# A change to a kernel

A Trainium2 kernel in raw Bass. Each change is traced through the code before it is run; then its result is given, and at the end why.

## The inputs

The reference program's inputs, by name, type and shape:

~~~text
L0_attn_x: float32 [2, 2048, 256]
L0_attn_W_aiv: float32 [256, 3072]
L0_attn_decay_bias: float32 [1024]
L0_attn_W_mix: float32 [1024, 256]
L0_attn_b_mix: float32 [256]
L0_ffn_router_DE: float32 [256, 8]
L0_ffn_w_in_shared_FD: float32 [512, 256]
L0_ffn_w_out_shared_DF: float32 [256, 512]
L0_ffn_w_swiglu_FD: float32 [512, 256]
L0_ffn_w_in_eDF: float32 [8, 256, 512]
L0_ffn_w_swiglu_eDF: float32 [8, 256, 512]
L0_ffn_w_out_eFD: float32 [8, 512, 256]
L0_c: float32 [2, 256]
L0_wmod: float32 [256, 1536]
L1_attn_Wq: float32 [256, 256]
L1_attn_Wk: float32 [64, 256]
L1_attn_Wv: float32 [64, 256]
L1_attn_Wo: float32 [256, 256]
L1_ffn_wqkv: float32 [2, 256, 1536]
L1_ffn_q_scale: float32 [2, 64]
L1_ffn_k_scale: float32 [2, 64]
L1_ffn_wo: float32 [2, 512, 256]
L1_ffn_ln_g: float32 [2, 256]
L1_ffn_ln_b: float32 [2, 256]
L1_ffn_w1: float32 [2, 256, 1364]
L1_ffn_b1: float32 [2, 1364]
L1_ffn_w2: float32 [2, 682, 256]
L1_ffn_b2: float32 [2, 256]
L1_c: float32 [2, 256]
L1_wmod: float32 [256, 1536]
~~~

## The kernel

This version passes the check below. Parts that the changes do not touch are left out, as marked.

~~~python
from contextlib import ExitStack
import numpy as np
import concourse.bass as bass
from concourse import mybir
F32 = mybir.dt.float32
F32R = mybir.dt.float32r
BF16 = mybir.dt.bfloat16
U32 = mybir.dt.uint32
I32 = mybir.dt.int32
ALU = mybir.AluOpType
ACT = mybir.ActivationFunctionType
AX_X = mybir.AxisListType.X
P = 128
D = 256
KD = D // P
NB = 2
SEQ = 2048
TPB = SEQ // P
NT = NB * TPB
BLK = 512
TB = BLK // P
NBLK = SEQ // BLK
EPS = 1e-5
MODS = ("shift_a", "scale_a", "gate_a", "shift_b", "scale_b", "gate_b")
SHIFT_A, SCALE_A, GATE_A, SHIFT_B, SCALE_B, GATE_B = range(6)
LN_SET = "natural_log_exp_and_others"
REC = 1024
NG = REC // P
# ... lines 29 to 31 left out
HALF = BLK // 2
# ... lines 33 to 37 left out
AH = 16
AHD = 16
AKV = 4
AG = AH // AKV
DEPTH = 2
LH = 8
LHD = 64
INNER = LH * LHD
KI = INNER // P
HID = 682
KH = -(-HID // P)
# ... lines 49 to 53 left out
FIRST_UNITS = NB * 4
SS_SCALE = 2.0 ** 20
SS_LOG = float(10 * np.log(2.0))
EXP = 8
FF = 512
KF = FF // P
CHOICES = 2
REGION = NB * SEQ + P
# ... lines 62 to 66 left out
class Pool:
    def __init__(self, nc, ctx, name, sems_until=None):
        self.nc, self.ctx, self.name = nc, ctx, name
        self.sems = []
        self.lifetime = sems_until or ctx
    def sb(self, name, shape, dt=F32):
        return self.ctx.enter_context(self.nc.sbuf_tensor(f"sb_{self.name}_{name}", shape, dt))
    def ps(self, name, shape, dt=F32):
        return self.ctx.enter_context(self.nc.psum_tensor(f"ps_{self.name}_{name}", shape, dt))
    def sem(self, name):
        self.sems.append(self.lifetime.enter_context(self.nc.semaphore(f"{self.name}_{name}")))
        return self.sems[-1]
    def clear_behind(self, pool):
        for sem in self.sems:
            pool.sem_clear(sem)
    def release(self):
        self.lifetime.close()
class BlockNorm:
    def __init__(self, m, keep, halves, scale, shift, banks=1, sems=None):
        self.banks = banks
        self.nc, self.keep, self.halves, self.scale, self.shift = m.nc, keep, halves, scale, shift
# ... lines 88 to 99 left out
    def normalise(self, dve, it, j=None):
        self.statistics(dve, it, j)
        for b in range(NB):
            self.scale_rows(dve, it, b, j)
    def statistics(self, dve, it, j=None):
        nc = self.nc
        j = it if j is None else j
        for b in range(NB):
            for t in range(TB):
                parts = self.halves(b, t, j)
                for k, part in enumerate(parts):
                    i = nc.vector.bn_stats(self.stats[:, b, t, k], part)
            i.then_inc(self.s_st, 1)
        dve.wait_ge(self.s_st, it * NB + NB)
        nc.vector.memset(self.settle[:], 0.0)
        for b in range(NB):
            for t in range(TB):
                i = nc.vector.bn_aggr(self.mv[:, b, t], self.stats[:, b, t, 0:len(self.halves(b, t, j))])
            i.then_inc(self.s_mv, 1)
# ... lines 119 to 129 left out
    def scale_rows(self, dve, it, b, j=None, ahead=False):
        nc = self.nc
        j = it if j is None else j
        dve.wait_ge(self.s_rstd, it * NB + b + 1)
        dve.wait_ge(self.s_mv, it * NB + b + 1)
        nc.vector.scalar_tensor_tensor(out=self.nmr[:, b], in0=self.mv[:, b, :, 0], scalar=-1.0,
                                       in1=self.rstd[:, b], op0=ALU.mult, op1=ALU.mult).then_inc(self.s_nmr, 1)
        dve.wait_ge(self.s_nmr, it * NB + b + 1)
        if ahead:
            dve.wait_ge(self.s_tr, ((it - 1) * NB + b + 1) * KD)
        for t in range(TB):
            parts = self.halves(b, t, j)
            w = D // len(parts)
            for k, part in enumerate(parts):
                i = nc.vector.tensor_scalar(self.xn[b][:, t, k * w:(k + 1) * w], part, self.rstd[:, b, t:t + 1],
                                            self.nmr[:, b, t:t + 1], ALU.mult, ALU.add)
        i.then_inc(self.s_xn, 1)
    def inverse_deviation(self, act, it):
        nc = self.nc
        for b in range(NB):
            act.wait_ge(self.s_mv, it * NB + b + 1)
            nc.scalar.activation(self.lnv[:, b], self.mv[:, b, :, 1], ACT.Ln,
                                 bias=self.keep["eps"][:, 0:1]).then_inc(self.s_ln, 1)
            act.wait_ge(self.s_ln, it * NB + b + 1)
            nc.scalar.activation(self.rstd[:, b], self.lnv[:, b], ACT.Exp, scale=-0.5).then_inc(self.s_rstd, 1)
    def turn(self, pe, it, b, k, bank, first=False):
# ... lines 156 to 180 left out
def gated_recurrence(nc, a, keep):
    x, modf, ident = keep["x"], keep["modf"], keep["ident"]
    XPARTS = ((0, 1), (1, 2), (2, 4), (4, 8))
    with ExitStack() as ctx:
# ... lines 185 to 189 left out
        rows = m.sb("rows", [NB, 4, D])
# ... lines 191 to 196 left out
        gate = m.sb("gate", [P, KD * NB])
        gbias = m.sb("gbias", [P, KD * NB])
        oT = m.sb("oT", [P, KD, HALF])
# ... lines 200 to 227 left out
        pso = m.ps("pso", [P, KD, HALF])
        pst = m.ps("pst", [P, BLK])
        s_w, s_wm, s_bm = m.sem("w_in"), m.sem("wmix_in"), m.sem("bmix_in")
        (s_init, s_gated, s_st, s_mv, s_ln, s_rstd, s_nmr, s_xn, s_tr, s_hT, s_oT, s_back) = (
            m.sem(n) for n in "init gated stats mv lnv rstd nmr xn tr hT oT back".split())
        (s_p, s_v, s_e, s_ec, s_u, s_l, s_lu, s_a, s_te, s_cum, s_rv, s_q, s_q2, s_ez, s_wt) = (
            m.sem(n) for n in "p v e ec u l lu a tend cum rv q q2 ez wt".split())
        s_tab, s_old, s_state, s_new, s_inc, s_mix, s_x = (
            m.sem(n) for n in "tables old state new inc mix xadd".split())
# ... lines 237 to 243 left out
        GROUPS = NB * NBLK
        US = GROUPS * NG
        TABLES = 6
        GUARDS = 4
# ... lines 248 to 252 left out
        with nc.Block() as block:
# ... lines 254 to 303 left out
            def _(act):
# ... lines 305 to 387 left out
                chunk_decays(US - 1)
# ... lines 389 to 394 stand in the diff
                    for n, (lo, hi) in enumerate(XPARTS):
                        if G == lo:
                            dve.wait_ge(s_xin[n], 16)
                    for t in range(TB):
                        i = nc.vector.bn_stats(stats[:, t], x[:, G * TB + t])
                    i.then_inc(s_st, 1)
                def columns(l, first, params):
                    done = 2 * l + first // SHIFT_B
# ... lines 403 to 408 left out
                def guard(l, q, part):
                    done = (l + part) * (GUARDS + 1)
# ... lines 411 to 435 left out
                def scale_rows(G):
                    dve.wait_ge(s_rstd, G + 1)
                    dve.wait_ge(s_mv, G + 1)
                    nc.vector.scalar_tensor_tensor(out=nmr[:], in0=mv[:, :, 0], scalar=-1.0, in1=rstd[:],
                                                   op0=ALU.mult, op1=ALU.mult).then_inc(s_nmr, 1)
                    dve.wait_ge(s_nmr, G + 1)
                    if G:
                        dve.wait_ge(s_tr, G * KD)
                    for t in range(TB):
                        i = nc.vector.tensor_scalar(xn[:, t], x[:, G * TB + t], rstd[:, t:t + 1], nmr[:, t:t + 1],
                                                    ALU.mult, ALU.add)
                    i.then_inc(s_xn, 1)
# ... lines 448 to 574 left out
                for s in range(US + CPB):
# ... lines 576 to 603 left out
                    if s < US and G + 1 < GROUPS:
# ... lines 605 to 608 left out
                        if g == 2:
                            scale_rows(G + 1)
# ... lines 611 to 616 stand in the diff
            @block.tensor
# ... lines 618 to 716 left out
def experts(nc, a, keep):
    with ExitStack() as ctx:
        m = Pool(nc, ctx, "moe", sems_until=keep["whole"])
        soft = {name: keep["soft"].sem(name) for name in ("before_in", "sorted")}
        t = {
            "w_in": m.sb("w_in", [P, EXP + 1, KD, FF]),
# ... lines 723 to 733 left out
def route_tokens(nc, a, keep, t):
    x, modf, ident = keep["x"], keep["modf"], keep["ident"]
    w_in, w_sw = t["w_in"], t["w_sw"]
    TI = NB * TB
    UF = NB * KF
# ... lines 739 to 747 stand in the diff
        w_out = m.sb("w_out", [P, KF, D])
# ... lines 749 to 753 left out
        before = m.sb("before", [P, P], BF16)
# ... lines 755 to 765 left out
        rows = m.sb("rows", [P, NBLK, TI, 2])
        gate = m.sb("gate", [P, TI, 2])
        gated = m.sb("gated", [P, TI, 2, D])
        act_f = m.sb("act_f", [P, 2, BLK])
        hid = m.sb("hid", [P, 2, KF, BLK])
# ... lines 771 to 783 left out
        pso = m.ps("pso", [P, TB, D])
# ... lines 785 to 794 left out
        with nc.Block() as block:
# ... lines 796 to 810 left out
            def _(pool):
# ... lines 812 to 814 left out
                for it in range(NBLK):
# ... lines 816 to 827 left out
                    for n in range(TI):
                        for c in range(2):
                            pool.indirect_dma_start(t["sorted"], bass.IndirectOffsetOnAxis(ap=rowu[:, n, c:c + 1], axis=0),
                                                    gated[:, n, c], None).then_inc(s_sorted, 16)
                    pool.wait_ge(s_settle, it + 1)
                    if it + 1 < NBLK:
                        for b in range(NB):
                            pool.wait_ge(s_og, it * NB + b + 1)
                            xt = x[:, it * TB + b * TPB:it * TB + b * TPB + TB]
# ... lines 837 to 844 stand in the diff
                    act.wait_ge(s_top, it + 1)
                    nc.scalar.activation(gate[:], top[:, :, 0:2], ACT.Exp, scale=-1.0).then_inc(s_es, 1)
                    for q in range(UF):
                        n = it * UF + q
                        act.wait_ge(s_pair, n + 1)
                        if q >= 2:
                            act.wait_ge(s_hid, n - 1)
# ... lines 852 to 855 left out
                        if ahead and q == UF - 1:
                            for b in range(NB):
                                for k in range(KD):
                                    norm.affine_chunk(act, it + 1, b, k, pst[:])
                for it in range(NBLK):
# ... lines 861 to 867 stand in the diff
                n_table = [0]
# ... lines 869 to 947 left out
                        nc.vector.tensor_tensor(og[:, b], pso[:], keep["gates"][:, 0, b:b + 1].broadcast_to([P, TB, D]),
                                                ALU.mult).then_inc(s_og, 1)
# ... lines 950 to 1042 left out
                    def down(b):
                        pe.wait_ge(s_hid, it * UF + (b + 1) * KF)
                        if b:
                            pe.wait_ge(s_og, it * NB + b)
                        for f in range(KF):
                            if ahead and b:
                                norm.turn(pe, it + 1, f // KD, f % KD, pst[:])
                            for n in range(TB):
                                i = nc.tensor.matmul(pso[:, n], hid[:, b, f, n * P:(n + 1) * P], w_out[:, f],
                                                     start=(f == 0 and n % 2 == 0), stop=(f == KF - 1 and n % 2 == 1),
                                                     skip_group_check=True)
                        i.then_inc(s_out, 1)
# ... lines 1055 to 1067 left out
def run_experts(nc, a, keep, t):
    w_in, w_sw, ident = t["w_in"], t["w_sw"], keep["ident"]
    FIRST, UNROLL = 5, 4
    with ExitStack() as ctx:
        m = Pool(nc, ctx, "exp", sems_until=keep["whole"])
        w_out = m.sb("w_out", [P, EXP + 1, KF, D])
        rows = m.sb("rows", [P, UNROLL, D])
        xT = m.sb("xT", [P, 2, KD, P])
        act_f = m.sb("act_f", [P, 2, FF])
        hid = m.sb("hid", [P, 2, FF])
# ... lines 1078 to 1080 left out
        ps = m.ps("ps", [P, 2, 2, FF])
        psh = m.ps("psh", [P, FF])
# ... lines 1083 to 1089 stand in the diff
            for n in range(1, FIRST):
                step(0, n)
# ... lines 1092 to 1095 left out
            for n in range(FIRST + rounds * UNROLL, XBLOCKS):
                step(0, n)
# ... lines 1098 to 1104 stand in the diff
                    row = sp.value_load(t["block_row"][0:1, bass.ds(base + k, 1)], min_val=0, max_val=LAST_ROW)
                    sp.dma_start(rows[:, k % UNROLL], t["sorted"][bass.ds(row, P)]).then_inc(s_in[k % UNROLL], 16)
                def store(base, k):
# ... lines 1108 to 1116 stand in the diff
                        load(base, k + 3)
                    if k >= 2:
# ... lines 1119 to 1165 left out
            def _(pe):
# ... lines 1167 to 1187 left out
                def down(base, k):
                    e = pe.value_load(t["block_expert"][0:1, bass.ds(base + k, 1)], min_val=0, max_val=EXP)
                    pe.wait_ge(s_hidT, base + k + 1)
                    if k:
                        pe.wait_ge(s_res, base + k)
                    else:
                        pe.wait_ge(s_wo, 16 * (EXP + 1))
                    for f in range(KF):
                        i = nc.tensor.matmul(pso[:, 0:D], hidT[:, k % 2, f * P:(f + 1) * P],
                                             w_out[:, bass.ds(e, 1), f].rearrange("p a f -> p (a f)"),
                                             start=(f == 0), stop=(f == KF - 1))
                    i.then_inc(s_out, 1)
# ... lines 1200 to 1203 left out
                def step(base, k):
# ... lines 1205 to 1208 left out
                    down(base, k - 1)
                pipeline(pe, step)
# ... lines 1211 to 1216 stand in the diff
    RINGS = 3
    TOKENS = 4
    QKV = D + 2 * AKV * AHD
    PLAIN, TURNED = 3, 3
    PARTS = 12
    FIRST_ROWS = 3
    GOT = 4
    with ExitStack() as ctx:
# ... lines 1225 to 1235 left out
        wo = m.sb("wo", [P, AG // 2, D])
        wog = m.sb("wog", [P, NB, AG // 2, D])
        kT = m.sb("kT", [P, NT, P])
# ... lines 1239 to 1244 left out
        raw = m.sb("raw", [P, AG * P])
# ... lines 1246 to 1248 left out
        sums = m.sb("sums", [P, AG * P])
        oT = m.sb("oT", [P, AG, P])
# ... lines 1251 to 1258 left out
        pso = m.ps("pso", [P, 512])
        psm = m.ps("psm", [P, 512])
        (s_w, s_pad, s_wog, s_sum, s_gated, s_in, s_st, s_mv, s_ln, s_rstd, s_nmr, s_xn, s_tr, s_hT, s_proj, s_qtok, s_ktok, s_qp, s_q, s_kp,
         s_k, s_v, s_zero, s_s, s_top, s_tt, s_qm, s_sT, s_e, s_cut, s_pv, s_raw, s_moved, s_logs, s_inv, s_oT, s_packed, s_out, s_x) = (
            m.sem(n) for n in ("w_in pad gated_wo sum gated in stats mv lnv rstd nmr xn tr hT proj qtok ktok qp q kp k v zero scores top topT "
                               "qm scoresT exp cut pv raw sums_moved logs inv oT oT_packed out xadd").split())
        s_lst, s_lmv, s_lln, s_lrstd, s_lnmr, s_lxn, s_lym = (
# ... lines 1266 to 1271 stand in the diff
            return u // TPB, u % TPB
# ... lines 1273 to 1285 left out
        with nc.Block() as block:
            @block.sync
            def _(sp):
                sp.dma_start(wqkv[:], a["att_wqkv"].rearrange("(k p) n -> p k n", p=P)).then_inc(s_w, 16)
                sp.dma_start(wo[:], a["att_wo"].rearrange("(g p) n -> p g n", p=P)).then_inc(s_w, 16)
                sp.dma_start(around[:], a["win_around"]).then_inc(s_w, 16)
# ... lines 1292 to 1294 left out
                def move_sums(u):
# ... lines 1296 to 1306 stand in the diff
                for u in range(NT + 1):
# ... lines 1308 to 1327 left out
                    nc.gpsimd.tensor_tensor(total[:, u % 2], total[:, u % 2], keep["gates"][:, 0, b], ALU.mult
                                            ).then_inc(s_gated, 1)
# ... lines 1330 to 1369 left out
            def _(act):
# ... lines 1371 to 1377 left out
                def normalise(u):
                    act.wait_ge(s_nmr, u + 1)
                    if u >= 2:
                        act.wait_ge(s_tr, u - 1)
                    nc.scalar.activation(xn[:, u % 2], x[:, u], ACT.Identity, scale=rstd[:, u % 2:u % 2 + 1],
                                         bias=nmr[:, u % 2:u % 2 + 1]).then_inc(s_xn, 1)
# ... lines 1384 to 1416 left out
                def copy_output(u):
                    act.wait_ge(s_pv, groups_before(u + 1))
                    if u:
# ... lines 1420 to 1425 stand in the diff
                        act.wait_ge(s_oT, u)
                    nc.scalar.activation(inverse[:], sums[:], ACT.Ln).then_inc(s_logs, 1)
                def invert_sums(u):
                    act.wait_ge(s_logs, u + 1)
                    nc.scalar.activation(inverse[:], inverse[:], ACT.Exp, scale=-1.0).then_inc(s_inv, 1)
                def step(s):
                    for k in range(SLOTS_PER_UNIT):
# ... lines 1433 to 1436 left out
                        if k == 1 and s + 2 < NT:
# ... lines 1438 to 1443 stand in the diff
                            copy_queries(s + 2)
# ... lines 1445 to 1452 left out
                        if k == 6 and s == NT:
# ... lines 1454 to 1459 stand in the diff
                    act.wait_ge(s_lln, 1)
# ... lines 1461 to 1471 left out
            def _(dve):
                def statistics(u):
                    dve.wait_ge(s_in, u + 1)
                    nc.vector.bn_stats(stats[:, u % 2], x[:, u]).then_inc(s_st, 1)
                    dve.wait_ge(s_st, u + 1)
                    if u >= 2:
                        dve.wait_ge(s_ln, u - 1)
                    nc.vector.bn_aggr(mv[:, u % 2], stats[:, u % 2]).then_inc(s_mv, 1)
# ... lines 1480 to 1486 left out
                    nc.vector.tensor_tensor(total[:, u % 2], total[:, u % 2], keep["gates"][:, 0, b], ALU.mult
                                            ).then_inc(s_gated, 1)
# ... lines 1489 to 1508 left out
                def maxima(u, k):
# ... lines 1510 to 1513 left out
                    first, pair = 0 if where(u)[1] else P, n // 2
                    if pair >= 2:
                        dve.wait_ge(s_top, 2 * (pair - 1))
                    for j in range(2):
# ... lines 1518 to 1523 stand in the diff
                        dve.wait_ge(s_out, u)
                    nc.vector.tensor_tensor(oT[:].rearrange("p g n -> p (g n)"), raw[:], inverse[:], ALU.mult).then_inc(s_oT, 1)
                def add_output(u):
                    dve.wait_ge(s_out, u + 1)
                    nc.vector.tensor_tensor(x[:, u], psm[:, 0:D], x[:, u], ALU.add).then_inc(s_x, 1)
                def step(s):
                    for k in range(SLOTS_PER_UNIT):
                        if k == 4 and s + 2 < NT:
                            copy_key_tokens(s + 2)
                        if k == 7 and s + 2 < NT:
# ... lines 1534 to 1539 stand in the diff
                            divide(s - 3)
                        if k == 1 and s + 3 < NT:
                            statistics(s + 3)
# ... lines 1543 to 1564 left out
                nc.vector.memset(ktok[:], 0.0).then_inc(s_pad, 1)
                nc.vector.memset(qtok[:], 0.0).then_inc(s_pad, 1)
                nc.vector.memset(v[:, :, :, 1], 1.0).then_inc(s_pad, 1)
                nc.vector.memset(sums[:], 1.0).then_inc(s_pad, 1)
                dve.wait_ge(s_pad, 4)
                nc.vector.memset(ktok[:, :, :, AHD:AHD + 1], -1.0).then_inc(s_pad, 1)
# ... lines 1571 to 1580 stand in the diff
            @block.tensor
            def _(pe):
# ... lines 1583 to 1650 left out
                def values(u, n):
# ... lines 1652 to 1659 left out
                    for p in range(AKV):
                        c = (p + 2) % 4
                        rows = slice(c * 32, (c + 1) * 32)
# ... lines 1663 to 1665 left out
                    i.then_inc(s_pv, 1)
# ... lines 1667 to 1672 stand in the diff
                    elif u + 2 < NT:
                        pe.wait_ge(s_qm, u + 3)
                    else:
                        pe.wait_ge(s_x, u)
# ... lines 1677 to 1679 left out
                def step(s):
                    for k in range(SLOTS_PER_UNIT):
# ... lines 1682 to 1707 left out
                        if k == 7 and 0 <= s - 1 < NT:
# ... lines 1709 to 1715 stand in the diff
    w, wo, scl, angles, mask, identb = (S[n] for n in ("w", "wo", "scl", "angles", "mask", "identb"))
    L, sem = layer, S["loc"]
    TILES = TPB * NB
    F = L * TILES
    with ExitStack() as ctx:
# ... lines 1721 to 1737 left out
        kT = m.sb("kT", [P, NB, KI, 2, P])
# ... lines 1739 to 1746 left out
        oT = m.sb("oT", [P, INNER])
        psa = m.ps("psa", [P, 3, 512])
        psw = m.ps("psw", [P, 2, 2, 512])
        pso = m.ps("pso", [P, 512])
        s_angles = [sem[f"angles_in{n}"] for n in range(RING)]
        s_carry, s_xs0, norm, I0 = sem["carry"], sem["shifted_first"], S["norm"], L * NBLK
        (s_w, s_k8, s_masks, s_pad, s_st, s_mv, s_ln, s_rstd, s_nmr, s_xn, s_ym, s_in, s_tab, s_hTp, s_hT, s_q,
         s_k, s_v, s_vcp, s_t1, s_t2, s_krot, s_krope, s_rope, s_sq, s_ss, s_ssm, s_lnss, s_rn, s_sc8, s_ksc) = (
            sem[n] for n in ("w_in", "scale_in", "masks_in", "pad", "stats", "mv", "lnv", "rstd", "nmr", "xn", "ymul", "in",
                             "tab", "hTp", "hT", "q", "k", "v", "vcp", "t1", "t2", "krot", "krope", "rope", "sq", "ss", "ssm",
                             "lnss", "rn", "sc8", "ksc"))
# ... lines 1758 to 1769 left out
        with nc.Block() as block:
# ... lines 1771 to 1790 left out
            def _(pool):
# ... lines 1792 to 1813 left out
                def spread_sums(i):
# ... lines 1815 to 1817 left out
                        pool.wait_ge(s_riTp, F + i)
# ... lines 1819 to 1829 stand in the diff
                    if i + 1 < TILES:
# ... lines 1831 to 1837 left out
            def _(act):
# ... lines 1839 to 1846 left out
                def normalise(i):
                    j, b, tile = at(i)
                    n = i - LEAD
                    act.wait_ge(s_nmr, n + 1)
                    if n >= 2:
                        act.wait_ge(s_ym, n - 1)
                    nc.scalar.activation(xn[:, n % 2], x[:, tile], ACT.Identity, scale=rstd[:, n % 2:n % 2 + 1],
                                         bias=nmr[:, n % 2:n % 2 + 1]).then_inc(s_xn, 1)
# ... lines 1855 to 1894 left out
                def copy_sums(i):
# ... lines 1896 to 1902 stand in the diff
                inverse_norms(0)
# ... lines 1904 to 1933 left out
                def statistics(i):
                    j, b, tile = at(i)
                    n = i - LEAD
                    nc.vector.bn_stats(stats[:, n % 2], x[:, tile]).then_inc(s_st, 1)
                    dve.wait_ge(s_st, n + 1)
                    if n >= 2:
                        dve.wait_ge(s_ln, n - 1)
                    nc.vector.bn_aggr(mv[:, n % 2], stats[:, n % 2]).then_inc(s_mv, 1)
# ... lines 1942 to 2064 left out
            def _(pe):
# ... lines 2066 to 2095 left out
                def masks(i):
# ... lines 2097 to 2100 left out
                    for hf in range(2):
                        for i2 in range(2):
                            nc.tensor.matmul(psw[:, hf, i2].rearrange("p (h n) -> p h n", h=2), identb[:],
                                             mask[:, form:form + 1].broadcast_to([P, 2, 2 * P]),
                                             start=True, stop=False, skip_group_check=True)
                def scores(i):
# ... lines 2107 to 2112 stand in the diff
                                hh, r = hf * 4 + h * 2 + i2, i2 * LHD
                                t = nc.tensor.matmul(psw[:, hf, i2, h * 256:(h + 1) * 256], qT[r:r + LHD, b, hh // 2],
                                                     kT[r:r + LHD, b, hh // 2].rearrange("p s n -> p (s n)"), start=False,
# ... lines 2116 to 2187 left out
    sem = S["loc"]
    sp.dma_start(S["w"][:], a["wqkv"][layer].rearrange("(k p) n -> p k n", p=P)).then_inc(sem["w_in"], 16)
    sp.dma_start(S["wo"][:], a["loc_wo"][layer].rearrange("(k p) n -> p k n", p=P)).then_inc(sem["w_in"], 16)
    sp.dma_start(S["scl"][:], a["qk_scale"][layer:layer + 1].broadcast_to([P, 2, LHD])).then_inc(sem["scale_in"], 16)
def load_mlp_weights(sp, a, S, layer):
    full, s_w = (KH - 1) * P, S["mlp"]["w_in"]
# ... lines 2194 to 2198 left out
def gated_mlp(nc, a, keep, S, layer):
    L, x, y, xs_b, sem = layer, keep["x"], S["y"], S["xs_b"], S["mlp"]
    w1, w2, b2, col = (S[n] for n in ("w1", "w2", "b2", "col"))
    LAST = L == DEPTH - 1
    with ExitStack() as ctx:
        m = Pool(nc, ctx, f"mlp{layer}")
# ... lines 2205 to 2223 stand in the diff
            @block.sync
            def _(sp):
                tail = y[:, NB * TPB - 1, P:D]
                sp.dma_start(xs_b[1:P, NB - 1, TPB - 1], tail[0:P - 1]).then_inc(s_xs, 16)
                sp.dma_start(xs_b[0:1, NB - 1, TPB], tail[P - 1:P]).then_inc(s_xs, 16)
                if not LAST:
# ... lines 2230 to 2245 stand in the diff
                        nc.gpsimd.tensor_tensor(yt, x[:, tiles(n)], yt, ALU.add).then_inc(s_fin, 1)
            @block.scalar
            def _(act):
# ... lines 2249 to 2255 left out
                for j in range(NBLK):
                    it, ahead = I0 + j, j + 1 < NBLK
# ... lines 2258 to 2276 left out
            def _(dve):
# ... lines 2278 to 2286 stand in the diff
                for j in range(NBLK):
                    it, ahead = I0 + j, j + 1 < NBLK
                    for q in range(UF):
                        n, f, b = it * UF + q, q % KH, q // KH
                        M = P if f < KH - 1 else HTAIL
                        dve.wait_ge(s_gl, n + 1)
                        c = 2 * KD + f
                        nc.vector.scalar_tensor_tensor(out=hid[0:M, b, f], in0=ps[0:M, q % 2, 0], scalar=col[0:M, c:c + 1],
                                                       in1=gl[0:M, q % 2], op0=ALU.add, op1=ALU.mult).then_inc(s_hid, 1)
                        if LAST and j and q == 1:
                            gate(j * NB - 1)
                        if ahead and q == STATS:
# ... lines 2299 to 2313 stand in the diff
                    for k in range(KD):
                        norm.turn(pe, it, b, k, pst[:, k])
                pe.wait_ge(s_w, (L + 1) * 80)
                for j in range(NBLK):
                    it, ahead = I0 + j, j + 1 < NBLK
                    def up(q):
# ... lines 2320 to 2323 left out
                        if q >= 2:
                            pe.wait_ge(s_hid, n - 1)
# ... lines 2326 to 2328 left out
                        for i2, k in turns:
                            at = i2 * HIGH if f == KH - 1 else 0
# ... lines 2331 to 2347 stand in the diff
                            turn(I0, 1)
                        if q == KH + 1:
# ... lines 2350 to 2355 left out
def attention_buffers(nc, ctx, keep):
    m = Pool(nc, ctx, "stk")
    S = {
# ... lines 2359 to 2364 left out
        "wo": m.sb("wo", [P, KI, D]),
# ... lines 2366 to 2372 left out
def mlp_buffers(keep, S):
    m = S["pool"]
    y = S["y"] = m.sb("y", [P, NT, D])
    xs_b = S["xs_b"] = m.sb("xs_b", [P, NB, TPB + 1, P])
    S["w1"] = m.sb("w1", [P, KD, 2 * HID])
# ... lines 2378 to 2384 stand in the diff
    S["norm"].hold(m, 0)
# ... lines 2386 to 2393 left out
        s_o = m.sem("stored")
# ... lines 2395 to 2399 left out
def build_program(nc, a, stages=(1, 2, 3, 4)):
    with ExitStack() as ctx:
        m = Pool(nc, ctx, "keep")
        keep = {
            "x": m.sb("x", [P, NT, D]),
            "ident": m.sb("ident", [P, P]),
            "modf": m.sb("modf", [P, 2, 6, KD * NB]),
            "gates": m.sb("gates", [P, 3, NB, D]),
# ... lines 2408 to 2412 left out
            "mod_rows": nc.dram_tensor("mod_rows", [DEPTH, NB, ROWS], F32).ap(),
            "results": nc.dram_tensor("expert_results", [XBLOCKS * P, D], F32).ap(),
            "sorted": nc.dram_tensor("sorted_tokens", [(EXP + 1) * REGION, D], F32).ap(),
# ... lines 2416 to 2421 left out
        with nc.Block() as block:
            @block.vector
            def _(dve):
                nc.vector.memset(keep["eps"][:], EPS).then_inc(s_c, 1)
                nc.vector.memset(keep["one"][:], 1.0).then_inc(s_c, 1)
                nc.vector.memset(keep["u_log"][:], U_LOG).then_inc(s_c, 1)
# ... lines 2428 to 2436 stand in the diff
                experts(nc, a, keep)
        if 3 in stages:
            S = attention_buffers(nc, ctx, keep)
# ... lines 2440 to 2465 left out
    wo = np.asarray(inputs["L1_attn_Wo"]).T.reshape(AKV, 2, AG // 2, AHD, D)
# ... lines 2467 to 2479 left out
        part = np.zeros((DEPTH, KH * P), np.float32)
# ... lines 2481 to 2489 left out
    before = np.where(key >= q, 0, far)
    after = np.where(key <= q, 0, far)
# ... lines 2492 to 2520 left out
~~~

## The check

Each version is built for the chip and then run in the instruction-level simulator with its race detector on. The run must end, and the outputs must be finite and agree with the reference within bounds. A version can fail by a data race, a semaphore race, a deadlock, NaN or inf, wrong values, a read of memory that it has not written, or a refusal by the build. The simulator fills memory that was never written with NaN and refuses most reads of bytes that still belong to an earlier tile.

## Change 1, to the kernel above

~~~diff
--- before.py
+++ after.py
@@ -389,6 +389,8 @@
                 copy_rows(1)
                 for n in range((US - NG - 6 + 3) // 4, 2 * GROUPS):
                     mixed(n)
+                    if n == 2 * GROUPS - 2:
+                        keep["route_norm"].inverse_deviation(act, 0)
             @block.vector
             def _(dve):
                 def statistics(G):
@@ -611,6 +613,8 @@
                     if s < US:
                         floors(s)
                 columns(1, SHIFT_A, 2)
+                dve.wait_ge(s_x, 2 * (NBLK + 1))
+                keep["route_norm"].statistics(dve, 0)
                 add_half(2 * GROUPS - 2)
                 guarded_rows(1)
                 add_half(2 * GROUPS - 1)
@@ -739,9 +743,7 @@
     with ExitStack() as ctx:
         m = Pool(nc, ctx, "route", sems_until=ExitStack())
         t["route"] = m
-        norm = BlockNorm(m, keep, lambda b, t, it: [x[:, bass.ds(it * TB + b * TPB + t, 1)]],
-                         lambda b, k: modf[:, 0, SCALE_B, NB * k + b:NB * k + b + 1],
-                         lambda b, k: modf[:, 0, SHIFT_B, NB * k + b:NB * k + b + 1])
+        norm = keep["route_norm"]
         for b in range(NB):
             norm.hold(m, b)
         hT = norm.hT
@@ -837,8 +839,6 @@
                             nc.gpsimd.tensor_tensor(xt, xt, og[:, b], ALU.add).then_inc(s_x, 1)
             @block.scalar
             def _(act):
-                nc.scalar.preload_act_table_set(LN_SET)
-                norm.inverse_deviation(act, 0)
                 norm.affine(act, 0, lambda b, k: ps[:, b, k])
                 def step(it, ahead):
                     nc.scalar.preload_act_table_set(LN_SET)
@@ -861,7 +861,8 @@
                     step(it, it + 1 < NBLK)
             @block.vector
             def _(dve):
-                norm.normalise(dve, 0)
+                for b in range(NB):
+                    norm.scale_rows(dve, 0, b)
                 nc.vector.memset(ones[:], 1.0).then_inc(s_ones, 1)
                 dve.wait_ge(s_w, 16 * 5)
                 nc.vector.tensor_copy(run[:], region[:]).then_inc(s_run, 1)
@@ -1083,7 +1084,7 @@
         pso = m.ps("pso", [P, 512])
         s_turned, s_xT, s_mid, s_sw, s_silu, s_hid, s_hturned, s_hidT, s_out, s_res = (
             m.sem(n) for n in "turned xT mid sw silu hid hturned hidT out res".split())
-        s_wo = m.sem("w_out_in")
+        s_wo = keep["soft"].sem("w_out_in")
         s_in = [m.sem(f"rows_in{n}") for n in range(UNROLL)]
         s_st = [m.sem(f"stored{n}") for n in range(UNROLL)]
         def pipeline(eng, step):
@@ -1098,7 +1099,11 @@
         with nc.Block() as block:
             @block.gpsimd
             def _(pool):
+                for e in range(EXP + 1):
+                    src = a["L0_ffn_w_out_eFD"][e] if e < EXP else a["shared_out"]
+                    pool.dma_start(w_out[:, e], src.rearrange("(k p) d -> p k d", p=P)).then_inc(s_wo, 16)
                 t["route"].clear_behind(pool)
+                keep["layer0"].clear_behind(pool)
             @block.sync
             def _(sp):
                 def load(base, k):
@@ -1108,9 +1113,6 @@
                     sp.dma_start(t["results"][bass.ds((base + k) * P, P)], res[:, k % UNROLL]).then_inc(s_st[k % UNROLL], 16)
                 for n in range(UNROLL):
                     load(0, n)
-                for e in range(EXP + 1):
-                    src = a["L0_ffn_w_out_eFD"][e] if e < EXP else a["shared_out"]
-                    sp.dma_start(w_out[:, e], src.rearrange("(k p) d -> p k d", p=P)).then_inc(s_wo, 16)
                 def step(base, k):
                     if not (isinstance(base, int) and k + 3 >= XBLOCKS):
                         sp.wait_ge(s_turned, base + k)
@@ -1211,6 +1213,7 @@
                 turn_hidden(0, XBLOCKS - 1)
                 down(0, XBLOCKS - 1)
     t["route"].release()
+    keep["layer0"].release()
 def windowed_attention(nc, a, keep, S):
     x, modf, ident, row, results = keep["x"], keep["modf"], keep["ident"], keep["row"], keep["results"]
     SC = float(AHD) ** -0.5
@@ -1266,6 +1269,8 @@
             m.sem(f"lead_{n}") for n in "stats mv ln rstd nmr xn ymul".split())
         s_got = [keep["soft"].sem(f"win_got{n}") for n in range(GOT)]
         SLOTS_PER_UNIT = AH // 2
+        def lanes(u, queue):
+            return range(AKV) if u < NT - 1 else range(queue * 2, queue * 2 + 2)
         def lead_tile(i):
             return i // NB + i % NB * TPB
         def where(u):
@@ -1296,11 +1301,11 @@
                     sp.wait_ge(s_raw, u + 1)
                     if u:
                         sp.wait_ge(s_logs, u)
-                    for c in range(AKV):
+                    for c in lanes(u, 0):
                         sp.dma_start(sums[c * 32:c * 32 + AHD], raw[c * 32 + AHD:c * 32 + 32]).then_inc(s_moved, 16)
                 def pack_output(u):
                     sp.wait_ge(s_oT, u + 1)
-                    for c in range(AKV):
+                    for c in lanes(u, 0):
                         sp.dma_start(oT[c * 32 + AHD:c * 32 + 32, 0:AG // 2], oT[c * 32:c * 32 + AHD, AG // 2:AG]
                                      ).then_inc(s_packed, 16)
                 sp.wait_ge(s_pad, 5)
@@ -1420,6 +1425,15 @@
                         act.wait_ge(s_moved, u * AKV * 16)
                         act.wait_ge(s_oT, u)
                     nc.scalar.copy(raw[:], pso[:]).then_inc(s_raw, 1)
+                def move_last_sums():
+                    act.wait_ge(s_raw, NT)
+                    for c in lanes(NT - 1, 1):
+                        act.dma_start(sums[c * 32:c * 32 + AHD], raw[c * 32 + AHD:c * 32 + 32]).then_inc(s_moved, 16)
+                def pack_last_output():
+                    act.wait_ge(s_oT, NT)
+                    for c in lanes(NT - 1, 1):
+                        act.dma_start(oT[c * 32 + AHD:c * 32 + 32, 0:AG // 2], oT[c * 32:c * 32 + AHD, AG // 2:AG]
+                                      ).then_inc(s_packed, 16)
                 def log_sums(u):
                     act.wait_ge(s_moved, (u + 1) * AKV * 16)
                     if u:
@@ -1438,6 +1452,9 @@
                             modulate(s + 2)
                         if k == 3 and 0 <= s - 2 < NT:
                             copy_output(s - 2)
+                        if k == 3 and s - 2 == NT - 1:
+                            act.wait_ge(s_logs, NT - 1)
+                            move_last_sums()
                         if k == 4 and s + 2 < NT:
                             copy_tokens(s + 2)
                         if k == 6 and s + 2 < NT:
@@ -1454,6 +1471,8 @@
                             lead_deviation()
                         if k == 2 and s == NT + 1:
                             lead_rows()
+                        if k == 7 and s == NT + 1:
+                            pack_last_output()
                 def lead_deviation():
                     act.wait_ge(s_lmv, 1)
                     nc.scalar.activation(lead_lnv[:], lead_mv[:, :, 1], ACT.Ln, bias=keep["eps"][:, 0:1]).then_inc(s_lln, 1)
@@ -1518,6 +1537,10 @@
                         nc.vector.tensor_tensor_reduce(masked[:, pair % 2, j, 0:keys], pss[:, (n + j) % PLAIN, 0:keys],
                                                        around[:, first:first + keys], 1.0, -3e38, ALU.add, ALU.max,
                                                        qtok[:, u % TOKENS, g, c + j, AHD:AHD + 1]).then_inc(s_top, 1)
+                def gate_output_weights(b):
+                    dve.wait_ge(s_w, 48)
+                    nc.vector.tensor_tensor(wog[:, b], wo[:], keep["gates"][:, 1, b:b + 1].broadcast_to([P, AG // 2, D]),
+                                            ALU.mult).then_inc(s_wog, 1)
                 def divide(u):
                     dve.wait_ge(s_inv, u + 1)
                     if u:
@@ -1534,6 +1557,8 @@
                             copy_keys(s + 2)
                         if k == 5 and s == -2:
                             combine(2)
+                        if k == 6 and s < 0:
+                            gate_output_weights(s + 2)
                         if 0 <= s < NT:
                             maxima(s, k)
                         if k == 0 and 0 <= s - 3 < NT:
@@ -1571,10 +1596,6 @@
                 combine(0)
                 statistics(0)
                 offsets(0)
-                dve.wait_ge(s_w, 48)
-                for b in range(NB):
-                    nc.vector.tensor_tensor(wog[:, b], wo[:], keep["gates"][:, 1, b:b + 1].broadcast_to([P, AG // 2, D]),
-                                            ALU.mult).then_inc(s_wog, 1)
                 combine(1)
                 dve.wait_ge(s_pad, 5)
                 steps(step)
@@ -1667,6 +1688,7 @@
                 def project_out(u):
                     b, _ = where(u)
                     pe.wait_ge(s_packed, (u + 1) * AKV * 16)
+                    pe.wait_ge(s_wog, 2)
                     if u + 5 < NT:
                         pe.wait_ge(s_qtok, u + 6)
                         pe.wait_ge(s_v, u + 6)
@@ -1709,7 +1731,6 @@
                             values(s - 1, 1)
                 pe.wait_ge(s_w, 48)
                 pe.wait_ge(s_pad, 5)
-                pe.wait_ge(s_wog, 2)
                 steps(step)
 def local_attention(nc, a, keep, S, layer):
     ident, x, y, xs_b = keep["ident"], keep["x"], S["y"], S["xs_b"]
@@ -1819,11 +1840,11 @@
                     nc.gpsimd.tensor_tensor(rotated(spread[:]), ri[:, b].unsqueeze(2).broadcast_to([P, LH, LHD]),
                                             keep["one"][:].unsqueeze(1).broadcast_to([P, LH, LHD]), ALU.mult
                                             ).then_inc(s_spread, 1)
-                nc.gpsimd.memset(v[:, :, 1], 0.0).then_inc(s_pad, 1)
-                nc.gpsimd.memset(kT[:, :, :, 1], 0.0).then_inc(s_pad, 1)
                 nc.gpsimd.memset(hT[:, :, 1, 0:1], 0.0).then_inc(s_pad, 1)
                 pool.wait_ge(s_k8, (L + 1) * 16)
                 tables(0)
+                nc.gpsimd.memset(v[:, :, 1], 0.0).then_inc(s_pad, 1)
+                nc.gpsimd.memset(kT[:, :, :, 1], 0.0).then_inc(s_pad, 1)
                 add_queries(0)
                 tables(1)
                 for i in range(TILES):
@@ -1896,7 +1917,7 @@
                     act.wait_ge(s_riTp, F + i + 1)
                     nc.scalar.copy(oT[:], psw[:, 0, 0]).then_inc(s_riT, 1)
                 nc.scalar.preload_act_table_set(LN_SET)
-                act.wait_ge(s_pad, (L + 1) * 3)
+                act.wait_ge(s_pad, L * 3 + 1)
                 copy_input(0)
                 squares(0)
                 copy_values(0)
@@ -2107,6 +2128,8 @@
                     j, b, _ = at(i)
                     pe.wait_ge(s_qT, F + i + 1)
                     pe.wait_ge(s_kT, F + i + 1)
+                    if i == 0:
+                        pe.wait_ge(s_pad, (L + 1) * 3)
                     for hf in range(2):
                         for h in range(2):
                             for i2 in range(2):
@@ -2205,19 +2228,23 @@
         norm = S["norm"]
         norm.hold(m, 1)
         hT = norm.hT
+        late = m.sb("late", [P, TB, D])
         gl = m.sb("gl", [P, 2, BLK])
         hid = m.sb("hid", [P, 2, KH, BLK])
         ps = m.ps("ps", [P, 2, 2, BLK])
         pso = m.ps("pso", [P, TB, D])
         pst = m.ps("pst", [P, KD, BLK])
         s_xs = S["loc"]["shifted"]
-        s_w, s_pair, s_gl, s_hid, s_out, s_yo, s_y, s_gate, s_fin, s_store = (
-            sem[n] for n in ("w_in", "pair", "gelu", "hid", "out", "yo", "y", "gated", "final", "stored"))
+        s_w, s_pair, s_gl, s_hid, s_out, s_yo, s_y, s_gate, s_fin, s_store, s_late = (
+            sem[n] for n in ("w_in", "pair", "gelu", "hid", "out", "yo", "y", "gated", "final", "stored", "late"))
         UF = NB * KH
         STATS = 3
         TURN = KH + 2
         I0 = L * NBLK
         BLOCKS = NBLK * NB
+        def late_rows(h):
+            first = tiles(BLOCKS - 1).start + h * (TB // 2)
+            return slice(first, first + TB // 2)
         def tiles(n):
             return slice(n // NB * TB + n % NB * TPB, n // NB * TB + n % NB * TPB + TB)
         with nc.Block() as block:
@@ -2230,16 +2257,27 @@
                     load_attention_weights(sp, a, S, L + 1)
                 else:
                     out = a["y"].rearrange("(t p) d -> p t d", p=P)
-                    for n in range(BLOCKS):
+                    for n in range(BLOCKS - 1):
                         sp.wait_ge(s_fin, n + 1)
                         sp.dma_start(out[:, tiles(n)], y[:, tiles(n)]).then_inc(s_store, 16)
-                    sp.wait_ge(s_store, 16 * BLOCKS)
+                    for h in range(2):
+                        sp.wait_ge(s_fin, BLOCKS + h)
+                        sp.dma_start(out[:, late_rows(h)], late[:, 2 * h:2 * h + 2]).then_inc(s_store, 16)
+                    sp.wait_ge(s_store, 16 * (BLOCKS + 1))
             @block.gpsimd
             def _(pool):
                 pool.wait_ge(s_w, (L + 1) * 80)
-                for n in range(BLOCKS):
+                nc.gpsimd.tensor_tensor(late[:], y[:, tiles(BLOCKS - 1)], b2[:].broadcast_to([P, TB, D]), ALU.add
+                                        ).then_inc(s_late, 1)
+                if LAST:
+                    pool.wait_ge(s_late, L + 1)
+                    nc.gpsimd.tensor_tensor(late[:], late[:], keep["gates"][:, 2, NB - 1:NB].broadcast_to([P, TB, D]), ALU.mult
+                                            ).then_inc(s_late, 1)
+                    pool.wait_ge(s_late, L + 2)
+                    nc.gpsimd.tensor_tensor(late[:], x[:, tiles(BLOCKS - 1)], late[:], ALU.add).then_inc(s_late, 1)
+                for n in range(BLOCKS - 1):
                     yt = y[:, tiles(n)]
-                    pool.wait_ge(s_yo, L * BLOCKS + n + 1)
+                    pool.wait_ge(s_yo, L * (BLOCKS + 1) + n + 1)
                     nc.gpsimd.tensor_tensor(yt, yt, b2[:].broadcast_to([P, TB, D]), ALU.add).then_inc(s_y, 1)
                     if LAST:
                         pool.wait_ge(s_gate, n + 1)
@@ -2278,9 +2316,23 @@
                 def gate(n):
                     b = n % NB
                     yt = y[:, tiles(n)]
-                    dve.wait_ge(s_y, L * BLOCKS + n + 1)
+                    dve.wait_ge(s_y, L * (BLOCKS - 1) + n + 1)
                     nc.vector.tensor_tensor(yt, yt, keep["gates"][:, 2, b:b + 1].broadcast_to([P, TB, D]),
                                             ALU.mult).then_inc(s_gate, 1)
+                def finish():
+                    dve.wait_ge(s_late, 4 if LAST else 1)
+                    done = L * (BLOCKS + 1) + BLOCKS - 1
+                    for h in range(2):
+                        part = pso[:, 2 * h:2 * h + 2]
+                        dve.wait_ge(s_out, done + h + 1)
+                        if LAST:
+                            g = gl[:, h].rearrange("p (t d) -> p t d", d=D)
+                            nc.vector.tensor_tensor(g, part, keep["gates"][:, 2, NB - 1:NB].broadcast_to([P, TB // 2, D]),
+                                                    ALU.mult).then_inc(s_yo, 1)
+                            dve.wait_ge(s_yo, done + h + 1)
+                            nc.vector.tensor_tensor(late[:, 2 * h:2 * h + 2], g, late[:, 2 * h:2 * h + 2], ALU.add).then_inc(s_fin, 1)
+                        else:
+                            nc.vector.tensor_tensor(y[:, late_rows(h)], part, late[:, 2 * h:2 * h + 2], ALU.add).then_inc(s_yo, 1)
                 dve.wait_ge(s_w, (L + 1) * 80)
                 dve.wait_ge(s_xs, (L + 1) * (TPB * NB - FIRST_UNITS) * 32)
                 norm.scale_rows(dve, I0, 1, 0)
@@ -2299,15 +2351,17 @@
                             norm.statistics(dve, it + 1, j + 1)
                         if ahead and q in (STATS + 2, STATS + 3):
                             norm.scale_rows(dve, it + 1, q - STATS - 2, j + 1, ahead=True)
-                        if q == KH + 3 or q == UF - 1:
+                        if q == UF - 1 and not ahead:
+                            if LAST:
+                                gate(j * NB)
+                            finish()
+                        elif q == KH + 3 or q == UF - 1:
                             bb = 0 if q == KH + 3 else 1
-                            dve.wait_ge(s_out, it * NB + bb + 1)
+                            dve.wait_ge(s_out, L * (BLOCKS + 1) + j * NB + bb + 1)
                             yt = y[:, j * TB + bb * TPB:j * TB + bb * TPB + TB]
                             nc.vector.tensor_tensor(yt, pso[:], yt, ALU.add).then_inc(s_yo, 1)
-                        if LAST and q == UF - 2:
+                        if LAST and q == UF - 2 and ahead:
                             gate(j * NB)
-                if LAST:
-                    gate(BLOCKS - 1)
             @block.tensor
             def _(pe):
                 def turn(it, b):
@@ -2331,17 +2385,23 @@
                             i = nc.tensor.matmul(ps[at:at + M, q % 2, i2], w1[:, k, i2 * HID + f * P:i2 * HID + f * P + M],
                                                  hT[b][:, k], start=(k == 0), stop=(k == KD - 1), skip_group_check=True)
                         i.then_inc(s_pair, 1)
-                    def down(b):
-                        pe.wait_ge(s_hid, it * UF + (b + 1) * KH)
-                        if j or b:
-                            pe.wait_ge(s_yo, it * NB + b)
+                    def products(b, rows):
                         for f in range(KH):
                             M = P if f < KH - 1 else HTAIL
-                            for t in range(TB):
+                            for t in rows:
                                 i = nc.tensor.matmul(pso[:, t], hid[0:M, b, f, t * P:(t + 1) * P], w2[0:M, f],
                                                      start=(f == 0 and t % 2 == 0), stop=(f == KH - 1 and t % 2 == 1),
                                                      skip_group_check=True)
                         i.then_inc(s_out, 1)
+                    def down(b):
+                        pe.wait_ge(s_hid, it * UF + (b + 1) * KH)
+                        if j or b:
+                            pe.wait_ge(s_yo, L * (BLOCKS + 1) + j * NB + b)
+                        if ahead or not b:
+                            products(b, range(TB))
+                        else:
+                            for h in range(2):
+                                products(b, range(2 * h, 2 * h + 2))
                     for q in range(UF):
                         up(q)
                         if j == 0 and q == 1:
@@ -2378,7 +2438,7 @@
     S["w2"] = m.sb("w2", [P, KH, D])
     S["b2"] = m.sb("b2", [P, 1, D])
     col = S["col"] = m.sb("col", [P, 2 * KD + 2 * KH])
-    S["mlp"] = {name: m.sem(f"mlp_{name}") for name in "w_in pair gelu hid out yo y gated final stored".split()}
+    S["mlp"] = {name: m.sem(f"mlp_{name}") for name in "w_in pair gelu hid out yo y gated final stored late".split()}
     sems = {name: m.sem(f"mlp_norm_{name}") for name in "stats mv lnv rstd nmr xn tr hT".split()}
     S["norm"] = BlockNorm(m, keep, lambda b, t, j: [y[:, j * TB + b * TPB + t, 0:P], xs_b[:, b, j * TB + t]],
                           lambda b, k: col[:, k:k + 1], lambda b, k: col[:, KD + k:KD + k + 1], banks=KD, sems=sems)
@@ -2428,9 +2488,12 @@
                 nc.vector.memset(keep["ss_log"][:], SS_LOG).then_inc(s_c, 1)
                 dve.wait_ge(s_c, 4)
         with ExitStack() as layer0:
-            early = Pool(nc, layer0, "layer0")
+            early = keep["layer0"] = Pool(nc, layer0, "layer0", sems_until=ExitStack())
             keep["moe_scale_row"] = early.sb("moe_scale_row", [P, NB, D])
             keep["moe_shift_row"] = early.sb("moe_shift_row", [P, NB, D])
+            keep["route_norm"] = BlockNorm(early, keep, lambda b, t, it: [keep["x"][:, it * TB + b * TPB + t]],
+                                           lambda b, k: keep["modf"][:, 0, SCALE_B, NB * k + b:NB * k + b + 1],
+                                           lambda b, k: keep["modf"][:, 0, SHIFT_B, NB * k + b:NB * k + b + 1])
             if 1 in stages:
                 gated_recurrence(nc, a, keep)
             if 2 in stages:
~~~

### Trace

1. The hunks in order.
- gated_recurrence, ACT: `route_norm.inverse_deviation(act, 0)` after `mixed(14)`. DVE: wait `s_x` >= 10, then `statistics(dve, 0)`.
- route_tokens: `norm` becomes `keep["route_norm"]`; its deviation and statistics for `it = 0` leave this block, `scale_rows` stays.
- run_experts: `w_out` DMAs move from sync to gpsimd, `s_wo` moves to the soft pool, layer0 semaphores are cleared and released.
- windowed attention: the last unit's `sums` and `oT` DMAs are split between SP and ACT (`s_moved`, `s_packed`). `wog` gating moves into the DVE steps, and the `s_wog` wait into `project_out`.
- local attention: memset order, ACT's `s_pad` wait becomes 3L+1, and PE waits 3(L+1) in `scores(0)`.
- gated_mlp: new `late` (4 KiB per partition) and `s_late`; the last down projection is split by halves; counts of `s_out`, `s_yo`, `s_y`, `s_gate`, `s_fin`, `s_store` change.
- build_program: `layer0` gets its own semaphore lifetime and the BlockNorm.

2. Are the x tiles final before the early statistics? With `it = 0` they are tiles 0 to 3 and 16 to 19, that is G = 0 and G = 4. The wait is `2 * (NBLK + 1)` = 10, two halves for each of G = 0..4. The DVE then has `add_half(14)` and `add_half(15)` still to issue, which belong to G = 7 and touch tiles 28 to 31. ACT waits for `s_mv`, raised before `add_half(14)`, so the DVE does not need `mixed(15)` first. No cycle appears. `scale_rows` in the next block waits `s_rstd` and `s_mv` for b + 1, values reached by these increments. The lambda's plain slice selects the same tile as `bass.ds`.

3. Is `w_out` complete before use? Nine gpsimd DMAs raise `s_wo` by 16 each, and PE's first `down` waits `16 * (EXP + 1)` = 144, the full total. The Trainium skill says only the full increment means that data landed; this waits for the full sum. The layer0 semaphores are cleared in a block after their last use. Closed.

4. Windowed attention, last unit u = NT-1 = 31. SP takes lanes 0 and 1, ACT lanes 2 and 3, so `s_moved` gains 4 * 16 and reaches 32 * 64, the value of `log_sums(31)`. Could ACT overwrite `sums` still read by the logarithm of unit 30? `act.wait_ge(s_logs, NT - 1)` closes that. ACT reads `raw` after `s_raw` >= NT. For `s_packed`, both queues issue after `s_oT` >= 32, and `divide(31)` waited `s_out` >= 31, so PE's preceding wait was already over. The full wait of 32 * 64 cannot be met by part of the lanes.

5. Could `pack_last_output` at k = 7, s = NT+1 precede `invert_sums(31)` on ACT and hang? The call of `invert_sums` is in lines left out; nothing printed shows a cycle. `gate_output_weights(s + 2)` runs for s = -2 and -1, consistent with `statistics(0)` in the prologue and `statistics(s + 3)` afterwards, so b is 0 and 1. PE waits `s_wog` >= 2 before using `wog`.

6. Local attention. The first GpSimd increment is now the `hT` memset, so 3L+1 guards `hT`. The later memsets touch slot 1 of `v` and `kT`. `scores(0)` waits 3(L+1) before reading both `kT` slots, and the reads of `v` for tile 0 follow it on PE. Overwriting slot 1 belongs to later tiles, which have to follow those reads; the copies' own waits are left out. Nothing printed fails.

7. MLP, arithmetic of `late`. L = 0: GpSimd raises `s_late` to 1, and `finish` waits 1. L = 1: 2, 3, 4 with waits L+1 = 2 and L+2 = 3, and `finish` waits 4. The tiles are `tiles(7)` = 28..31. The result, x + gate * (y + b2) + gate * product, is the old value regrouped. In layer 0 `finish` writes y rows only after `s_late`, so GpSimd's read is done.

8. PSUM and the scratch. `pso` is 4 tiles of 1 KiB, so rows 0 and 1 are one bank and rows 2 and 3 the next. `products(1, range(0, 2))` starts at t = 0, the second half at t = 2, each in its own bank, so the DVE read of half 0 shares no bank with PE's half 1. `gl[:, h]` holds 512 values = 2 x 256. Its readers raised `s_hid`, which PE awaited before raising `s_out`, so reuse is ordered.

9. Counts of `s_out` and `s_yo`. Seven whole downs, then two halves: 9 = BLOCKS + 1 per layer. `finish` has `done` = 9L + 7 and waits 9L + 8 and 9L + 9. `s_yo` gets 7 + 2 = 9. `s_y` gets 7 per layer and `gate` waits 7L + n + 1. Gates run 0, 1, 2, 3, 4, 5, 6: at j = 3, q = 1 `gate(5)`, at q = UF-1 `gate(6)`. All agree.

10. `s_fin` in the last layer. GpSimd, for n = 0..6: after `pool.wait_ge(s_gate, n + 1)` it runs `tensor_tensor(yt, x[:, tiles(n)], yt, ALU.add).then_inc(s_fin, 1)`. The DVE in `finish` runs `late[:, 2 * h:2 * h + 2] ... .then_inc(s_fin, 1)` for h = 0, 1. SP waits 7 for n = 6, then 8 and 9 for the halves. Two engines raise one semaphore; is GpSimd's seventh increment ordered before the DVE's first?

11. The DVE path: `gate(6)` waits `s_y` >= 7 + 6 + 1 = 14 and raises `s_gate` to 7. Only then can GpSimd begin the add on `tiles(6)` = 12..15. The DVE goes straight on to `finish`, waiting `s_late` >= 4 (met at the start of the block), `s_out` >= 17 and `s_yo` >= 17. PE's `down(1)` for j = 3 waits `s_hid` and `s_yo` >= 9 + 7 = 16. Neither `s_hid`, `s_yo`, `s_out` nor `s_late` depends on GpSimd's add for n = 6. No wait on `s_fin` stands in the DVE or PE lines of this path.

12. So with `s_fin` = 6, either engine can supply the seventh increment. If the DVE's h = 0 comes first, `sp.wait_ge(s_fin, 7)` passes and SP stores `y[:, tiles(6)]` while GpSimd is still adding x into it. If GpSimd finishes late, the wait for 8 can likewise be met by both DVE halves without it. Before the change GpSimd alone raised `s_fin`, so the counts were exact.

13. Rest of the hunk: `s_store` totals 7 + 2 = 9 DMAs = 16 * 9, matching the final wait. `late` adds 4 KiB; the SBUF total cannot be formed from the printed lines.

14. Weighing: placement of `invert_sums` and the space total are unseen, and nothing printed makes them faults. The fault in steps 10 to 12 rests on printed lines and does not depend on a schedule for its lack of order. It would also expose a data race on `y[:, tiles(6)]`, but its root is a wait that unordered increments of two engines can meet. The forecast is a semaphore race on `s_fin` at the end of the last MLP.

Verdict before the run: it fails with a semaphore race (chance of passing: 5 in 100).

### Result

The version failed with a semaphore race.

~~~text
SemaphoreRace: DVE (I-29871) increments semaphore 175:stk_mlp_final from 7 to 8 and is not ordered after SP (I-29335)'s wait for it >= 7, which can be met by Pool (I-29376) (incremented it to 7) and also by this update: on hardware the wait may pass after either.
~~~

## Trying a fix

Steps 10 to 12 found this: semaphore 175, `stk_mlp_final`, is `s_fin`; Pool raised it to 7, DVE from 7 to 8, and SP's wait is `>= 7`. The repair separates the engines' counts: `s_late`, already awaited at 4 by DVE, can count its halves without delaying `finish`.

~~~diff
--- before.py
+++ after.py
@@ -2262,5 +2262,5 @@
                         sp.dma_start(out[:, tiles(n)], y[:, tiles(n)]).then_inc(s_store, 16)
                     for h in range(2):
-                        sp.wait_ge(s_fin, BLOCKS + h)
+                        sp.wait_ge(s_late, 5 + h)
                         sp.dma_start(out[:, late_rows(h)], late[:, 2 * h:2 * h + 2]).then_inc(s_store, 16)
                     sp.wait_ge(s_store, 16 * (BLOCKS + 1))
@@ -2331,5 +2331,5 @@
                                                     ALU.mult).then_inc(s_yo, 1)
                             dve.wait_ge(s_yo, done + h + 1)
-                            nc.vector.tensor_tensor(late[:, 2 * h:2 * h + 2], g, late[:, 2 * h:2 * h + 2], ALU.add).then_inc(s_fin, 1)
+                            nc.vector.tensor_tensor(late[:, 2 * h:2 * h + 2], g, late[:, 2 * h:2 * h + 2], ALU.add).then_inc(s_late, 1)
                         else:
                             nc.vector.tensor_tensor(y[:, late_rows(h)], part, late[:, 2 * h:2 * h + 2], ALU.add).then_inc(s_yo, 1)
~~~

Pool alone now raises `s_fin`, to 7. In the last layer Pool brings `s_late` from 1 to 4, DVE waits for 4 and then makes it 5 and 6, which SP awaits before each half's store. Every DVE increment follows all of Pool's, and Pool's own waits for 2 and 3 precede its increment to 4. No buffer or semaphore is added. The remaining risk is a fault elsewhere that the first report hid. Chance of passing: 88 in 100.

The patched version passed the check.

The pass confirms that, with the DVE's halves counted on `s_late`, the check reports no race and no other fault; the patched version was not run on a chip. The patch cures the fault and gives up nothing of the change. A DVE wait for `s_fin` >= 7 before its first increment would also order the counts, but would tie `finish` to GpSimd's seventh add.

## Why change 1 failed

The rule, which the race detector applies, is that an increment not counted by a wait for at least a count, where it could meet that wait in place of a counted one, must be ordered after that wait or after the increments that the wait counted. Before the change one engine raised `s_fin` for every block, so its own order protected each threshold.

A chip could be harmed: the Trainium skill says engines run independently and synchronise only through semaphores. If the DVE's first half finishes first, SP may store `y[:, tiles(6)]` before x is added (not run).

The trace in hindsight. Steps 10 to 12 decided it, and they hold. Recounted: `done` = 16, waits 17 and 18 on `s_out`, 16 on `s_yo` for PE's last down, 14 on `s_y`, nine stores. All agree. The possible early store in step 12 follows from the same fault, and the patched version does not have it. Steps 5 and 6 rested on left-out lines (`invert_sums`'s call, the later tiles' copies), and step 13 left the SBUF total open; the pass of the patched version settles these for the check.

To carry over. When a second engine starts to raise a semaphore that one engine used to raise alone, check every smaller threshold still waited for: each new increment that could meet such a wait in place of a counted one must be ordered after those waits or after the increments that they count, or go on a semaphore of its own, or on one whose earlier increments the new engine has already awaited.
